# A change to a kernel

A Trainium2 kernel in raw Bass. Each change is traced through the code before it is run; then its result is given, and at the end why.

## The inputs

The reference program's inputs, by name, type and shape:

~~~text
x: float32 [8, 512, 512]
ctx_1024: float32 [8, 512, 512]
fside_1x16xSxS2_0: float32 [1, 16, 512, 512]
mask_Bx1xSxS2_ik1: int32 [8, 1, 512, 512]
L0_xattn_Wq: float32 [512, 512]
L0_xattn_bq: float32 [512]
L0_xattn_Wk: float32 [512, 512]
L0_xattn_bk: float32 [512]
L0_xattn_Wv: float32 [512, 512]
L0_xattn_bv: float32 [512]
L0_xattn_Wo: float32 [512, 512]
L0_xattn_bo: float32 [512]
L0_ffn_W1: float32 [2048, 512]
L0_ffn_W2: float32 [512, 2048]
L0_ffn_ln_g: float32 [512]
L0_ffn_ln_b: float32 [512]
L0_ffn_router_W: float32 [256, 512]
L0_ffn_router_b: float32 [256]
L0_ffn_raw_U: float32 [256, 512]
L0_ffn_raw_V: float32 [256, 512]
L0_ffn_gamma: float32 [1, 1, 512]
~~~

## The kernel

This version passes the check below. Parts that the changes do not touch are left out, as marked.

~~~python
from contextlib import ExitStack
import concourse.bass as bass
from concourse import mybir
P = 128
F32 = mybir.dt.float32
F32R = mybir.dt.float32r
I32 = mybir.dt.int32
ALU = mybir.AluOpType
ACT = mybir.ActivationFunctionType
AX_X = mybir.AxisListType.X
PASSES = ((0, 0), (0, 1), (1, 0))
B, S, D, H = 8, 512, 512, 16
DK = D // H
NT = S // P
NC = D // P
HG = P // DK
FF = 2048
NF = FF // P
NB = 256
NL = NB // P
LN_EPS = 1e-5
UNIT_EPS = 1e-6
TAU = 10.0
MASKED = 1.0e9
QSCALE = -1.0 / float(DK) ** 0.5
def build(nc, x, ctxT, bias, mask, WqT, bq, WkT, bk, WvT, bv, WoT, bo, W1T, W2T,
          ln_g, ln_b, rWT, rb, rawU, rawV, gamma, out):
    q_d, k_d = (nc.dram_tensor(n, (NC * B, P, S), F32, kind="Internal").ap() for n in ("q_d", "k_d"))
    v_d = nc.dram_tensor("v_d", (NC * B, S, P), F32, kind="Internal").ap()
    pos_d = nc.dram_tensor("pos_d", (B, S, S), F32, kind="Internal").ap()
    att_d = nc.dram_tensor("att_d", (NC * B, P, S), F32, kind="Internal").ap()
    wo_d = nc.dram_tensor("wo_d", (2, P, NC * D), F32, kind="Internal").ap()
    wf_d = nc.dram_tensor("wf_d", (NF, P, 4, D), F32, kind="Internal").ap()
    with ExitStack() as top:
        ident = top.enter_context(nc.sbuf_tensor("ident", [P, P], F32))
        ones = top.enter_context(nc.sbuf_tensor("ones", [P, P], F32))
        neg_half = top.enter_context(nc.sbuf_tensor("neg_half", [P, NT], F32))
# ... lines 38 to 43 left out
class Ahead:
    def __init__(self, nc, stack):
        def sb(name, shape):
            return stack.enter_context(nc.sbuf_tensor("h_" + name, shape, F32))
        self.q, self.k = sb("q", [P, NT, S]), sb("k", [P, NT, S])
        self.pos = sb("pos", [P, NT, S])
        self.bias = sb("bias", [P, HG, S])
        self.qk_in = [stack.enter_context(nc.semaphore(f"h_qk_in{n}")) for n in range(NT)]
        self.bias_in = [stack.enter_context(nc.semaphore(f"h_bias_in{n}")) for n in range(NT)]
        self.pos_in, self.q_out, self.wf_out = (
            stack.enter_context(nc.semaphore("h_" + n)) for n in ("pos_in", "q_out", "wf_out"))
class Kept:
    def __init__(self, nc, stack):
        def sb(name, shape, dt=F32):
            return stack.enter_context(nc.sbuf_tensor("k_" + name, shape, dt))
        self.wo = [sb("wo_h", [P, NC, D], F32R), sb("wo_l", [P, NC, D], F32R)]
        self.az = sb("az", [P, NT, D])
        self.x1 = sb("x1", [P, 2, NT, D])
        self.bo_r = sb("bo_r", [P, D])
        self.wo_in, self.lat_in, self.bo_in, self.x_in, self.att_in, self.xb_done = (
            stack.enter_context(nc.semaphore("k_" + n))
            for n in ("wo_in", "lat_in", "bo_in", "x_in", "att_in", "xb_done"))
def tokens(ap):
    return ap.rearrange("(t p) n -> p t n", p=P)
def need(eng, semaphore, count):
    if not isinstance(count, int) or count > 0:
        eng.wait_ge(semaphore, count)
def gate(eng, passed):
    eng.sem_inc(passed, 1)
def behind(g, j, lag, steps, rounds):
    if j - lag >= 0:
        return None if isinstance(g, int) and g == rounds else (g, j - lag)
    return None if isinstance(g, int) and g == 0 else (g - 1, j - lag + steps)
def walk_rounds(eng, step, last, steps, rounds):
    for g in range(rounds):
        for j in range(steps):
            step(g, j, True)
    for j in range(last):
        step(rounds, j, False)
def project(nc, ident, ones, neg_half, x, ctxT, mask, WqT, bq, WkT, bk, WvT, bv, W1T, W2T,
            q_d, k_d, v_d, pos_d, wf_d, bias, WoT, wo_d, ahead):
    NPJ = 3 * NC
    NPB = 4
    with ExitStack() as ctx:
        def sb(name, shape, dt=F32):
            return ctx.enter_context(nc.sbuf_tensor("p_" + name, shape, dt))
        def sem(name):
            return ctx.enter_context(nc.semaphore("p_" + name))
# ... lines 92 to 116 left out
        ps_t = ctx.enter_context(nc.psum_tensor("p_ps_t", [P, NC, S], F32))
        ps_j = ctx.enter_context(nc.psum_tensor("p_ps_j", [P, NPB, D], F32))
# ... lines 119 to 138 left out
        K_AT, V_AT, Q_AT = 0, NC, NC + NT
        NVQ = NT + NC
        staging = ((2, m_raw[:, :, :].bitcast(F32), vw_in, WvT), (0, pos[:, :, :], qw_in, WqT))
        def walk(eng, body):
            for b in range(B):
                body(b, b < B - 1)
# ... lines 145 to 147 left out
            def load_weight(n):
                _, raw, loaded, source = staging[n]
                sp.dma_start(raw, tokens(source)).then_inc(loaded, 16)
# ... lines 151 to 155 left out
            def load_x(b):
                sp.dma_start(x_raw[:, :, :], tokens(x[b])).then_inc(x_in, 16)
            def load_c(b):
                sp.dma_start(c_raw[:, :, :], tokens(ctxT[b])).then_inc(c_in, 16)
            def load_m(b):
                sp.dma_start(m_raw[:, :, :], tokens(mask[b])).then_inc(m_in, 16)
            def store_qk(b, src, dst, out):
                sp.dma_start(dst.rearrange("(c b) p n -> b p c n", c=NC)[b], src[:, :, :]).then_inc(out, 16)
            def load_ff(b):
                for f in range(2):
                    sp.dma_start(wf[:, f, 0, :].rearrange("p (c n) -> p c n", c=NC),
                                 W1T.rearrange("(c p) (f n) -> f p c n", p=P, n=P)[2 * b + f]).then_inc(wf_in, 16)
                    sp.dma_start(wf[:, f, 1, :], W2T.rearrange("(f p) n -> f p n", p=P)[2 * b + f]).then_inc(wf_in, 16)
            def store_ff(b):
                for f in range(2):
                    sp.dma_start(wf_d[2 * b + f][:, 0:2, :], wf_h[:, f, :, :].bitcast(F32)).then_inc(wf_out, 16)
                    sp.dma_start(wf_d[2 * b + f][:, 2:4, :], wf_l[:, f, :, :].bitcast(F32)).then_inc(wf_out, 16)
            def store_wo():
                for n, part in enumerate((wf_h, wf_l)):
                    sp.dma_start(wo_d[n], part[:, :, :, :].rearrange("p f i n -> p (f i n)").bitcast(F32)) \
                        .then_inc(wo_out, 16)
# ... lines 177 to 236 left out
            load_weight(1)
            sp.wait_ge(w_low, 1)
            load_m(0)
            sp.dma_start(wf[:, :, :, :].rearrange("p f i n -> p (f i) n"), tokens(WoT)).then_inc(wo_in, 16)
            walk(sp, body)
            sp.wait_ge(pos_out, 16 * (B + 1))
            sp.wait_ge(k_out, 16 * (B + 1))
            sp.wait_ge(v_out, 16 * NC * (B + 1))
        @block.gpsimd
        def _(pool):
            pool.memset(ident[:, :], 0.0).then_inc(consts_zeroed, 1)
            pool.memset(ones[:, :], 1.0).then_inc(consts_made, 1)
            pool.memset(neg_half[:, :], -0.5).then_inc(consts_made, 1)
            pool.wait_ge(consts_zeroed, 1)
            pool.affine_select(out=ident[:, :], in_=ident[:, :], compare_op=ALU.not_equal, fill=1.0, base=0,
                               pattern=[[-1, P]], channel_multiplier=1).then_inc(consts_made, 1)
            pool.wait_ge(consts_made, 3)
            def body(b, more):
                pool.wait_ge(var_done, b + 1)
                pool.tensor_tensor(out=rstd[:, :], in0=var_e[:, :], in1=neg_half[:, :], op=ALU.pow) \
                    .then_inc(rstd_done, 1)
                if b == 0:
                    pool.wait_ge(wo_high, 1)
                    pool.tensor_tensor(out=wf_l[:, :, :, :], in0=wf[:, :, :, :], in1=wf_h[:, :, :, :].bitcast(F32),
                                       op=ALU.subtract).then_inc(wo_low, 1)
                pool.wait_ge(wf_high, b + 1)
                if b == 0:
                    pool.wait_ge(wo_out, 32)
                pool.tensor_tensor(out=wf_l[:, :, :, :], in0=wf[:, :, :, :], in1=wf_h[:, :, :, :].bitcast(F32),
                                   op=ALU.subtract).then_inc(wf_low, 1)
            walk(pool, body)
        @block.vector
        def _(dve):
            dve.sem_inc(bank_free, NPB)
            def weight_low(k):
                n, raw, _, _ = staging[k]
                dve.wait_ge(w_high, k + 1)
                dve.tensor_tensor(out=w_l[n][:, :, :], in0=raw, in1=w_h[n][:, :, :].bitcast(F32),
                                  op=ALU.subtract).then_inc(w_low, 1)
            def context_low(b):
                dve.wait_ge(cT_high, b)
                dve.tensor_tensor(out=cT_l[:, :, :], in0=c_raw[:, :, :], in1=cT_h[:, :, :].bitcast(F32),
                                  op=ALU.subtract).then_inc(cT_low, 1)
            def body(b, more):
                dve.wait_ge(x_in, 16 * b + 16)
                for t in range(NT):
                    dve.bn_stats(stats[:, t, :], x_raw[:, t, :]).then_inc(stats_done, 1)
                dve.wait_ge(stats_done, NT * (b + 1))
                gate(dve, passed)
                for t in range(NT):
                    dve.bn_aggr(mv[:, t, :], stats[:, t, :]).then_inc(mv_done, 1)
                dve.wait_ge(mv_done, NT * (b + 1))
                dve.tensor_scalar(var_e[:, :], mv[:, :, 1], LN_EPS, None, ALU.add).then_inc(var_done, 1)
                dve.wait_ge(rstd_done, b + 1)
                for t in range(NT):
                    dve.tensor_scalar(xn[:, t, :], x_raw[:, t, :], mv[:, t, 0:1], rstd[:, t:t + 1],
                                      ALU.subtract, ALU.mult).then_inc(xn_done, 1)
                if b == 0:
                    weight_low(0)
                for c in range(NC):
                    dve.wait_ge(xT_high, NC * b + c + 1)
                    dve.tensor_tensor(out=xT_l[:, c, :], in0=ps_t[:, c, :], in1=xT_h[:, c, :].bitcast(F32),
                                      op=ALU.subtract).then_inc(xT_low, 1)
                if b == 0:
                    weight_low(1)
                    dve.wait_ge(w_low, 2)
                dve.wait_ge(m_in, 16 * b + 16)
                dve.wait_ge(pos_out, 16 * (b + 1))
                dve.tensor_scalar(pos[:, :, :], m_raw[:, :, :], 0.0, MASKED, ALU.is_equal, ALU.mult) \
                    .then_inc(pos_done, 1)
                dve.wait_ge(pos_done, b + 1)
                dve.tensor_reduce(pos_min[:, :], pos[:, :, :], AX_X, ALU.min).then_inc(min_done, 1)
                dve.wait_ge(min_done, b + 1)
                dve.tensor_scalar(q_fac[:, :], pos_min[:, :], 0.0, None, ALU.is_equal).then_inc(fac_done, 1)
                dve.wait_ge(fac_done, b + 1)
                for t in range(NT):
                    dve.tensor_scalar(fac_diag[:, t, :], ident[:, :], q_fac[:, t:t + 1], None, ALU.mult) \
                        .then_inc(diag_done, 1)
                for t in range(NT):
                    n = V_AT + t
                    dve.wait_ge(projected, NPJ * b + n + 1)
                    if t == 0:
                        dve.wait_ge(v_out, 16 * NC * (b + 1))
                    dve.tensor_tensor(out=v_s[:, t, :], in0=ps_j[:, n % NPB, :], in1=bv_r[:, :], op=ALU.add) \
                        .then_inc(bank_free, 1)
                if more:
                    context_low(b + 1)
                dve.wait_ge(fac_row_done, b + 1)
                for c in range(NC):
                    n = Q_AT + c
                    dve.wait_ge(projected, NPJ * b + n + 1)
                    if c == 0:
                        dve.wait_ge(q_out, 16 * (b + 1))
                    dve.scalar_tensor_tensor(out=q_s[:, c, :], in0=ps_j[:, n % NPB, :], scalar=bq_c[:, c:c + 1],
                                             in1=fac_row[:, :], op0=ALU.add, op1=ALU.mult) \
                        .then_inc(bank_free, 1)
            for c in range(NC):
                dve.wait_ge(piece_high, 2 * c + 1)
                dve.tensor_tensor(out=w_l[1][:, c, :], in0=xn[:, c, :], in1=w_h[1][:, c, :].bitcast(F32),
                                  op=ALU.subtract).then_inc(piece_low, 1)
                dve.wait_ge(piece_high, 2 * c + 2)
                dve.tensor_tensor(out=cT_l[:, c, :], in0=c_raw[:, c, :], in1=cT_h[:, c, :].bitcast(F32),
                                  op=ALU.subtract).then_inc(piece_low, 1)
            dve.wait_ge(consts_made, 3)
            dve.tensor_copy(ones_r[:, :], ones[:, :]).then_inc(diag_done, 1)
            dve.wait_ge(small_in, 48)
            walk(dve, body)
        @block.scalar
        def _(act):
            def weight_high(k):
                n, raw, loaded, _ = staging[k]
                act.wait_ge(loaded, 16)
                act.activation(w_h[n][:, :, :], raw, ACT.Copy).then_inc(w_high, 1)
            def context_high(b):
                act.wait_ge(c_in, 16 * b)
                act.activation(cT_h[:, :, :], c_raw[:, :, :], ACT.Copy).then_inc(cT_high, 1)
            def body(b, more):
                if b == 0:
                    weight_high(0)
                act.wait_ge(k_out, 16 * (b + 1))
                for c in range(NC):
                    n = K_AT + c
                    act.wait_ge(projected, NPJ * b + n + 1)
                    act.activation(k_s[:, c, :], ps_j[:, n % NPB, :], ACT.Identity, bias=bk_c[:, c:c + 1]) \
                        .then_inc(k_done, 1)
                for c in range(NC):
                    act.wait_ge(x_turned, NC * b + c + 1)
                    act.activation(xT_h[:, c, :], ps_t[:, c, :], ACT.Copy).then_inc(xT_high, 1)
                if b == 0:
                    weight_high(1)
                    act.wait_ge(wo_in, 16)
                    act.activation(wf_h[:, :, :, :], wf[:, :, :, :], ACT.Copy).then_inc(wo_high, 1)
                if more:
                    act.wait_ge(projected, NPJ * b + V_AT + NT)
                    context_high(b + 1)
                act.wait_ge(fac_turned, b + 1)
                act.activation(fac_row[:, :], ps_t[:, 0, :], ACT.Copy, scale=QSCALE).then_inc(fac_row_done, 1)
                act.wait_ge(wf_in, 64 * (b + 1))
                act.wait_ge(wf_out, 64 * (b + 1))
                act.wait_ge(wo_out, 32)
                act.activation(wf_h[:, :, :, :], wf[:, :, :, :], ACT.Copy).then_inc(wf_high, 1)
            for c in range(NC):
                act.wait_ge(piece_in[c], 32)
                act.activation(w_h[1][:, c, :], xn[:, c, :], ACT.Copy).then_inc(piece_high, 1)
                act.activation(cT_h[:, c, :], c_raw[:, c, :], ACT.Copy).then_inc(piece_high, 1)
            act.wait_ge(small_in, 48)
            walk(act, body)
        @block.tensor
        def _(pe):
            pe.wait_ge(consts_made, 3)
            def body(b, more):
                def product(n, pairs):
                    if n < V_AT:
                        pe.wait_ge(bank_free, NVQ * b + n + 1)
                    elif n < Q_AT:
                        pe.wait_ge(k_done, NC * b + n - V_AT + 1)
                    else:
                        pe.wait_ge(bank_free, NPB + NVQ * b + n - Q_AT + 1)
                    for k, (w, m) in enumerate(pairs):
                        if b == 0 and n == K_AT and k % len(PASSES) == 0:
                            pe.wait_ge(piece_low, 2 * (k // len(PASSES)) + 2)
                        last = pe.matmul(ps_j[:, n % NPB, :], w, m, start=k == 0, stop=k == len(pairs) - 1)
                    last.then_inc(projected, 1)
                def features(w, a, c):
                    cs = slice(c * P, (c + 1) * P)
                    return [(w[m][:, k, cs], a[n][:, k, :]) for k in range(NC) for m, n in PASSES]
                need(pe, cT_low, b)
                for c in range(NC):
                    product(K_AT + c, features((w_h[1], w_l[1]), (cT_h, cT_l), c))
                pe.wait_ge(xn_done, NT * (b + 1))
                for c in range(NC):
                    if c == 0:
                        need(pe, fac_row_done, b)
                    for t in range(NT):
                        last = pe.transpose(ps_t[:, c, t * P:(t + 1) * P], xn[:, t, c * P:(c + 1) * P],
                                            ident[:, :])
                    last.then_inc(x_turned, 1)
                pe.wait_ge(w_low, 1)
                for t in range(NT):
                    ts = slice(t * P, (t + 1) * P)
                    product(V_AT + t, [(a[:, k, ts], w[:, k, :]) for k in range(NC)
                                       for a, w in ((cT_h, w_h[2]), (cT_h, w_l[2]), (cT_l, w_h[2]))])
                pe.wait_ge(diag_done, NT * (b + 1) + 1)
                pe.wait_ge(xT_low, NC * b + 1)
                pe.matmul(ps_t[:, 0, :], ones_r[:, :], fac_diag[:, :, :].rearrange("p t n -> p (t n)"),
                          start=True, stop=True).then_inc(fac_turned, 1)
                pe.wait_ge(w_low, 2)
                pe.wait_ge(xT_low, NC * (b + 1))
                for c in range(NC):
                    product(Q_AT + c, features((w_h[0], w_l[0]), (xT_h, xT_l), c))
            walk(pe, body)
def attend(nc, ident, bias, q_d, k_d, v_d, pos_d, att_d, x, wo_d, bo, rawU, rawV, kept, ahead):
    NG = 4
    GQ = NT
    QR = NG * GQ
    TR = QR * HG
    ROUNDS = NC * B // NG
    NN = 4
    HALF = S // 2
    BANK = (0, 1, 0, 2)
    DVE_NBM = (1, 3, 5, 7, 9, 11)
    with ExitStack() as ctx:
        def sb(name, shape, dt=F32):
            return ctx.enter_context(nc.sbuf_tensor("a_" + name, shape, dt))
        def sem(name):
            return ctx.enter_context(nc.semaphore("a_" + name))
        q, k = ahead.q, ahead.k
        v = sb("v", [P, NG, NT, P])
        pos_more = sb("pos", [P, NG - 1, NT, S])
        bias_more = sb("bias_t", [P, HG, NT - 1, S])
        t_s = sb("t_s", [P, NN, HG, S])
        nmax = sb("nmax", [P, NN, HG])
        pT = sb("pT", [P, 2, HG, NT, HALF])
        total = sb("total", [P, 2, 2, HG])
        rinv = sb("rinv", [P, 2, 2, HG, 1])
        r_cols = sb("r_cols", [P, 2, 2, HG, DK])
        r_rows = sb("r_rows", [P, 2, HALF])
        y = sb("y", [P, 2, S])
        ps_s = ctx.enter_context(nc.psum_tensor("a_ps_s", [P, HG, S], F32))
        ps_t = ctx.enter_context(nc.psum_tensor("a_ps_t", [P, 3, S], F32))
        ps_o = ctx.enter_context(nc.psum_tensor("a_ps_o", [P, HALF], F32))
        qk_in = ahead.qk_in
        v_in = [sem(f"v_in{n}") for n in range(NG)]
        pos_in = [ahead.pos_in] + [sem(f"pos_in{n}") for n in range(1, NG)]
        bias_in = [sem(f"bias_in{t}") for t in range(NT)]
        nbm_pool, nbm_dve = sem("nbm_pool"), sem("nbm_dve")
        scored, summed, exped, turned = sem("scored"), sem("summed"), sem("exped"), sem("turned")
        kept_act, kept_dve, weighed = sem("kept_act"), sem("kept_dve"), sem("weighed")
        inverted, cols_spread = sem("inverted"), sem("cols_spread")
        rows_turned, rows_kept = sem("rows_turned"), sem("rows_kept")
        y_done = sem("y_done")
        y_out = [sem("y_out0"), sem("y_out1")]
        passed = sem("passed")
        def pos_rows(j, qt, end):
            return ahead.pos[:, qt:end, :] if j == 0 else pos_more[:, j - 1, qt:end, :]
        def bias_rows(i, end, qt):
            return ahead.bias[:, i:end, :] if qt == 0 else bias_more[:, i:end, qt - 1, :]
        def wait_bias(eng, hg, qt):
            eng.wait_ge(*((ahead.bias_in[qt], 16) if hg == 0 else (bias_in[qt], 16 * hg)))
        def lagged(g, j, lag):
            return behind(g, j, lag, QR, ROUNDS)
        def half_end(g, j, lag):
            at = lagged(g, j, lag)
            return at if at and at[1] % 2 == 1 else None
        def group(at):
            return NG * at[0] + at[1] // GQ
        def walk(eng, step, last):
            walk_rounds(eng, step, last, QR, ROUNDS)
        def quad(at):
            return QR * at[0] + at[1]
        def half(at):
            return QR // 2 * at[0] + at[1] // 2
        def nbm_by_dve(j, i):
            return i == HG - 1 and j in DVE_NBM
        def count(owns, at, i):
            own = sum(owns(jj, ii) for jj in range(QR) for ii in range(HG))
            here = sum(owns(jj, ii) for jj in range(at[1] + 1) for ii in range(HG if jj < at[1] else i + 1))
            return own * at[0] + here
        def tiles(at):
            return HG * (QR * at[0] + at[1])
        block = ctx.enter_context(nc.Block())
        @block.sync
        def _(sp):
            def load_pos(g, j):
                sp.dma_start(pos_rows(j, 0, NT), tokens(pos_d[g % (B // NG) * NG + j])).then_inc(pos_in[j], 16)
            def load_qk(g, j):
                sp.dma_start(q[:, j, :], q_d[NG * g + j]).then_inc(qk_in[j], 16)
                sp.dma_start(k[:, j, :], k_d[NG * g + j]).then_inc(qk_in[j], 16)
            def load_v(g, j):
                sp.dma_start(v[:, j, :, :], tokens(v_d[NG * g + j])).then_inc(v_in[j], 16)
            def store(n, j):
                sp.wait_ge(y_done, 2 * n + 2)
                sp.dma_start(att_d[n], y[:, j % 2, :]).then_inc(y_out[j % 2], 16)
            def before(g, j):
                return (g, j - 1) if j else (g - 1, NG - 1)
            sp.sem_inc(y_out[0], 16)
            sp.sem_inc(y_out[1], 16)
            for qt in range(1, NT):
                sp.dma_start(bias_rows(0, HG, qt), bias[0, 0:HG, qt * P:(qt + 1) * P, :].rearrange("h p n -> p h n")) \
                    .then_inc(ahead.bias_in[qt], 16)
                if qt == 1:
                    load_v(0, 0)
            for j in range(1, NG):
                load_pos(0, j)
                load_v(0, j)
            sp.wait_ge(ahead.q_out, 16 * (B + NC))
            sp.wait_ge(ahead.wf_out, 64 * (B + 1))
            def round_of(g, first):
                for j in range(NG):
                    sp.wait_ge(summed, TR * g + HG * GQ * (j + 1))
                    load_pos(g + 1, j)
                    load_qk(g + 1, j)
                    if not (first and j == 0):
                        pg, pj = before(g, j)
                        n = NG * pg + pj
                        sp.wait_ge(weighed, 2 * NT * (n + 1))
                        load_v(pg + 1, pj)
                        store(n, pj)
            for n in range(2):
                sp.dma_start(kept.wo[n][:, :, :].rearrange("p c n -> p (c n)").bitcast(F32), wo_d[n]).then_inc(kept.wo_in, 16)
            sp.dma_start(kept.x1[:, 0, :, :], tokens(x[0])).then_inc(kept.x_in, 16)
            sp.dma_start(kept.x1[:, 1, 0:NL, :], tokens(rawU)).then_inc(kept.lat_in, 16)
            sp.dma_start(kept.x1[:, 1, NL:2 * NL, :], tokens(rawV)).then_inc(kept.lat_in, 16)
            sp.dma_start(kept.bo_r[:, :], bo.rearrange("(a n) -> a n", a=1).broadcast_to([P, D])).then_inc(kept.bo_in, 16)
            round_of(0, True)
            for g in range(1, ROUNDS - 1):
                round_of(g, False)
            sp.wait_ge(weighed, 2 * NT * NG * (ROUNDS - 1))
            load_v(ROUNDS - 1, NG - 1)
            store(NG * (ROUNDS - 1) - 1, NG - 1)
            first_last = (NC - 1) * B
            sp.wait_ge(y_out[0], 16 * (first_last // 2 + 2))
            sp.dma_start(kept.az[:, :, :], att_d.rearrange("(c b) p n -> b p c n", c=NC)[0]).then_inc(kept.att_in, 16)
            for j in range(NG):
                store(NG * (ROUNDS - 1) + j, j)
            for n in range(2):
                sp.wait_ge(y_out[n], 16 * (NC * B // 2 + 1))
        @block.gpsimd
        def _(pool):
            def load_bias(hg, qt):
                rows = slice(qt * P, (qt + 1) * P)
                pool.dma_start(bias_rows(0, HG, qt), bias[0, hg * HG:(hg + 1) * HG, rows, :].rearrange("h p n -> p h n")) \
                    .then_inc(bias_in[qt], 16)
            def step(hg, g, j, half):
                b, qt = j // GQ, j % GQ
                if qt == 0:
                    pool.wait_ge(pos_in[b], 16 * g + 16)
                if half == 0 and b == 0:
                    wait_bias(pool, hg, qt)
                n = HG - nbm_by_dve(j, HG - 1)
                for first, end in ((0, n),) if g + j else ((i, i + 1) for i in range(n)):
                    pool.wait_ge(turned, tiles((g, j)) + end)
                    pool.tensor_tensor(out=t_s[:, j % NN, first:end, :],
                                       in0=pos_rows(b, qt, qt + 1).broadcast_to([P, end - first, S]),
                                       in1=bias_rows(first, end, qt), op=ALU.subtract).then_inc(nbm_pool, end - first)
            halves = B // NG
            for hg in range(NC):
                for half in range(halves):
                    g = hg * halves + half
                    for j in range(QR):
                        step(hg, g, j, half)
                        if hg < NC - 1 and half == halves - 1 and j >= QR - GQ:
                            pool.wait_ge(nbm_pool, count(lambda j, i: not nbm_by_dve(j, i), (g, j), HG - 1))
                            load_bias(hg + 1, j % GQ)
            pool.wait_ge(kept.x_in, 16)
            pool.wait_ge(kept.bo_in, 16)
            for t in range(NT):
                pool.tensor_tensor(out=kept.x1[:, 0, t, :], in0=kept.x1[:, 0, t, :], in1=kept.bo_r[:, :], op=ALU.add) \
                    .then_inc(kept.xb_done, 1)
        @block.tensor
        def _(pe):
            pe.sem_inc(turned, NN * HG)
            def step(g, j, more):
                if more:
                    b, qt = j // GQ, j % GQ
                    if qt == 0:
                        pe.wait_ge(qk_in[b], 32 * g + 32)
                    if at := lagged(g, j, 1):
                        pe.wait_ge(summed, tiles(at) + HG)
                    if at := half_end(g, j, 3):
                        pe.wait_ge(rows_kept, half(at) + 1)
                    for i in range(HG):
                        rows = slice(i * DK, (i + 1) * DK)
                        pe.matmul(ps_s[:, i, :], q[rows, b, qt * P:(qt + 1) * P], k[rows, b, :],
                                  start=True, stop=True).then_inc(scored, 1)
                def turn(at, i):
                    if i == 0:
                        need(pe, kept_act, 2 * quad(at))
                    elif i == 2:
                        pe.wait_ge(kept_act, 2 * quad(at) + 1)
                    else:
                        need(pe, kept_dve, 2 * quad(at) - 2 + (i + 1) // 2)
                    pe.wait_ge(exped, tiles(at) + i + 1)
                    for kt in range(NT):
                        last = pe.transpose(ps_t[:, BANK[i], kt * P:(kt + 1) * P],
                                            t_s[:, at[1] % NN, i, kt * P:(kt + 1) * P], ident[:, :])
                    last.then_inc(turned, 1)
                def weigh(at, kt):
                    b, h = at[1] // GQ, at[1] % GQ // 2
                    if kt == 0:
                        if h == 0:
                            pe.wait_ge(v_in[b], 16 * at[0] + 16)
                        need(pe, y_done, half(at))
                        pe.wait_ge(kept_dve, 2 * quad(at) + 2)
                        pe.wait_ge(kept_act, 2 * quad(at) + 2)
                    for i in range(HG):
                        rows = slice(i * DK, (i + 1) * DK)
                        last = pe.matmul(ps_o[rows, :], v[:, b, kt, rows],
                                         pT[:, h, i, kt, :], start=kt == 0, stop=kt == NT - 1)
                    last.then_inc(weighed, 1)
                def spread(at):
                    pe.wait_ge(cols_spread, half(at) + 1)
                    pe.wait_ge(summed, tiles((g, j)) + 1 if more else TR * ROUNDS)
                    for n in range(2):
                        last = pe.transpose(ps_s[:, 0, n * P:(n + 1) * P],
                                            r_cols[:, at[1] // 2 % 2, n, :, :].rearrange("p h k -> p (h k)"), ident[:, :])
                    last.then_inc(rows_turned, 1)
                at = lagged(g, j, 1)
                if at:
                    turn(at, 0)
                    turn(at, 1)
# ... lines 638 to 650 left out
        def keep_tile(at, i):
            j = at[1]
            return (pT[:, j % GQ // 2, i, :, j % 2 * P:(j % 2 + 1) * P],
                    ps_t[:, BANK[i], :].rearrange("p (k n) -> p k n", k=NT))
        def half_free(eng, at):
            if at[1] % 2 == 0:
                need(eng, weighed, 2 * NT * group(at) + NT * (at[1] % GQ // 2) - NT)
        @block.vector
        def _(dve):
            def take_bias(g, j):
                b, qt, i = j // GQ, j % GQ, HG - 1
                if b == 0:
                    wait_bias(dve, g // (B // NG), qt)
                dve.tensor_tensor(out=ps_s[:, i:i + 1, :], in0=ps_s[:, i:i + 1, :], in1=bias_rows(i, i + 1, qt), op=ALU.subtract) \
                    .then_inc(nbm_dve, 1)
                dve.wait_ge(pos_in[b], 16 * g + 16)
                dve.wait_ge(turned, tiles((g, j)) + i + 1)
                dve.wait_ge(nbm_dve, count(nbm_by_dve, (g, j), i))
            def row_min(g, j, i):
                dve.wait_ge(scored, tiles((g, j)) + i + 1)
                if nbm_by_dve(j, i):
                    take_bias(g, j)
                    added = pos_rows(j // GQ, j % GQ, j % GQ + 1)
                else:
                    dve.wait_ge(nbm_pool, count(lambda j, i: not nbm_by_dve(j, i), (g, j), i))
                    added = t_s[:, j % NN, i:i + 1, :]
                gate(dve, passed)
                dve.tensor_tensor_reduce(t_s[:, j % NN, i:i + 1, :], ps_s[:, i:i + 1, :], added, 1.0, 3.0e38,
                                         ALU.add, ALU.min, nmax[:, j % NN, i:i + 1]).then_inc(summed, 1)
            def keep(at, i):
                dve.wait_ge(turned, HG * NN + tiles(at) + i + 1)
                half_free(dve, at)
                dst, src = keep_tile(at, i)
                dve.tensor_copy(dst, src).then_inc(kept_dve, 1)
# ... lines 685 to 710 left out
            def keep(at, i):
                act.wait_ge(turned, HG * NN + tiles(at) + i + 1)
                half_free(act, at)
                dst, src = keep_tile(at, i)
                act.activation(dst, src, ACT.Copy).then_inc(kept_act, 1)
# ... lines 716 to 735 left out
def blend(nc, ident, ones, neg_half, x, att_d, ln_g, ln_b, rWT, rb, gamma, wf_d, kept, ahead, out):
    LAG = 2
    NG = 4
    NW = 4
    TURNS = NC + NL
    with ExitStack() as ctx:
        def sb(name, shape, dt=F32):
            return ctx.enter_context(nc.sbuf_tensor("n_" + name, shape, dt))
        def sem(name):
            return ctx.enter_context(nc.semaphore("n_" + name))
# ... lines 746 to 773 left out
        ps_m = ctx.enter_context(nc.psum_tensor("n_ps_m", [P, 2, S], F32))
        ps_h = ctx.enter_context(nc.psum_tensor("n_ps_h", [P, 2, S], F32))
        ps_y = ctx.enter_context(nc.psum_tensor("n_ps_y", [P, NT, D], F32))
# ... lines 777 to 803 left out
        ADD_AT = 5
        O_AT = (6, 7)
        Z_AT = 9
        R_AT = (10, 11, 12)
        FIRST_R = 2
        def h_step(b):
            return 6 if b == 0 else 1
        def att_halves(m):
            return [a[:, 1, :, :] for a in zT] if m == 0 else [a[:, :, :] for a in aT]
        def z_bank(m, c):
            return ps_y[:, c, :] if m == 0 else ps_m[:, c % 2, :]
        def walk(eng, body):
            for b in range(B):
                body(b, b % 2, b < B - 1)
        def block_before(b, f, lag):
            if f >= lag:
                return b, f - lag
            return None if isinstance(b, int) and b == 0 else (b - 1, f - lag + NF)
# ... lines 822 to 824 left out
            def row(v, n):
                return v.rearrange("(a n) -> a n", a=1).broadcast_to([P, n])
            def load_w1(slot, f):
                sp.dma_start(w1[:, slot, :, :, :].rearrange("p h c n -> p h (c n)").bitcast(F32),
                             wf_d[f][:, 0::2, :]).then_inc(w1_in[slot], 16)
            def load_w2(slot, f):
                sp.dma_start(w2[:, slot, :, :].bitcast(F32), wf_d[f][:, 1::2, :]).then_inc(w2_in[slot], 16)
            def load_att(b):
                sp.dma_start(az[:, :, :], att_d.rearrange("(c b) p n -> b p c n", c=NC)[b]).then_inc(att_in, 16)
            def load_x(b, p):
                sp.dma_start(x1[:, p, :, :], tokens(x[b])).then_inc(x_in, 16)
            def store(b, p):
                sp.wait_ge(y_done, NT * (b + 1))
                sp.dma_start(tokens(out[b]), x1[:, p, :, :]).then_inc(y_out, 16)
# ... lines 839 to 877 left out
            def add_bo(m, p, tiles):
                pool.wait_ge(x_in, 16 * m + 16)
                for t in tiles:
                    pool.tensor_tensor(out=x1[:, p, t, :], in0=x1[:, p, t, :], in1=bo_r[:, :], op=ALU.add) \
                        .then_inc(xb_done, 1)
# ... lines 883 to 897 left out
            def body(b, p, more):
                for f in range(NF):
                    n = NF * b + f
                    pool.wait_ge(g_high, n + 1)
                    pool.tensor_tensor(out=g_l[:, f % NG, :], in0=g_f[:, f % NG, :], in1=g_h[:, f % NG, :].bitcast(F32),
                                       op=ALU.subtract).then_inc(g_low, 1)
                    if more and b > 0 and f == ADD_AT:
                        add_bo(b + 1, 1 - p, range(NT))
                    if more and f == O_AT[1]:
                        roots(b + 1)
# ... lines 908 to 910 left out
            def split(n, hi, lo, src):
                dve.tensor_copy(hi, src).then_inc(w_high, 1)
                dve.wait_ge(w_high, n + 1)
                dve.tensor_tensor(out=lo, in0=src, in1=hi.bitcast(F32), op=ALU.subtract).then_inc(w_low, 1)
            def att_low(m):
                hi, lo = att_halves(m)
                for c in range(NC):
                    dve.wait_ge(a_high, NC * m + c + 1)
                    dve.tensor_tensor(out=lo[:, c, :], in0=az[:, c, :], in1=hi[:, c, :].bitcast(F32),
                                      op=ALU.subtract).then_inc(a_low, 1)
            def residual(m, p, tiles):
                for t in tiles:
                    dve.wait_ge(xb_done, NT * m + t + 1)
                    dve.wait_ge(o_ready, NT * m + t + 1)
                    mixed = ps_y[:, t, :] if m == 0 else ps_m[:, t % 2, :]
                    dve.tensor_tensor(out=x1[:, p, t, :], in0=mixed, in1=x1[:, p, t, :], op=ALU.add) \
                        .then_inc(o_read, 1)
                    dve.wait_ge(o_read, NT * m + t + 1)
                    dve.bn_stats(stats[:, t, :], x1[:, p, t, :]).then_inc(stats_done, 1)
            def moments(m):
                need(dve, vz_done, 4 * m)
                dve.wait_ge(stats_done, NT * (m + 1))
                gate(dve, passed)
                for t in range(NT):
                    dve.bn_aggr(mv[:, t, :], stats[:, t, :]).then_inc(mv_done, 1)
                dve.wait_ge(mv_done, NT * (m + 1))
                dve.tensor_scalar(var_e[:, :], mv[:, :, 1], LN_EPS, None, ALU.add).then_inc(var_done, 1)
            def normalise(m, p):
                dve.wait_ge(rstd_done, m + 1)
                for t in range(NT):
                    dve.tensor_scalar(az[:, t, :], x1[:, p, t, :], mv[:, t, 0:1], rstd[:, t:t + 1],
                                      ALU.subtract, ALU.mult).then_inc(z_done, 1)
            def low(n, src, dst, src_high):
                dve.wait_ge(t_high, n)
                dve.tensor_tensor(out=dst, in0=src, in1=src_high.bitcast(F32),
                                  op=ALU.subtract).then_inc(t_low, 1)
            def z_lows(m, p):
                for c in range(NC):
                    low(TURNS * m + c + 1, z_bank(m, c), zT[1][:, p, c, :], zT[0][:, p, c, :])
            def h_lows(m):
                for c in range(NL):
                    low(TURNS * m + NC + c + 1, ps_m[:, c % 2, :], hT[1][:, c, :], hT[0][:, c, :])
            def logits(m, t):
                if t == 0:
                    dve.wait_ge(vz_done, 4 * m + 4)
                dve.wait_ge(r_ready, NT * m + t + 1)
                dve.scalar_tensor_tensor(out=rc[:, t, :], in0=ps_m[:, t % 2, 0:NB], scalar=rs[:, t:t + 1],
                                         in1=r_row[:, :], op0=ALU.mult, op1=ALU.add).then_inc(r_read, 1)
            def clip(m):
                dve.wait_ge(r_read, NT * (m + 1))
                dve.tensor_scalar(rc[:, :, :], rc[:, :, :], -TAU, TAU, ALU.max, ALU.min).then_inc(clip_done, 1)
            def choose(m):
                dve.wait_ge(clip_done, m + 1)
                gate(dve, passed)
                for t in range(NT):
                    dve.max(top[:, t, :], rc[:, t, :]).then_inc(top_done, 1)
                dve.wait_ge(top_done, NT * (m + 1))
                gate(dve, passed)
                for t in range(NT):
                    dve.match_replace(sel[:, t, :], top[:, t, :], rc[:, t, :], -1.0e30).then_inc(rep_done, 1)
                dve.wait_ge(rep_done, NT * (m + 1))
                dve.tensor_tensor(out=sel[:, :, :], in0=sel[:, :, :], in1=rc[:, :, :], op=ALU.not_equal) \
                    .then_inc(sel_done, 1)
# ... lines 974 to 993 left out
            def gains(m):
                dve.wait_ge(dinv_done, 2 * m + 2)
                dve.wait_ge(tanh_done, m + 1)
                dve.tensor_tensor(out=coef[:, :], in0=coef[:, :], in1=tanh_s[:, :], op=ALU.mult).then_inc(coef_done, 1)
                dve.wait_ge(coef_done, m + 1)
                dve.wait_ge(hl_read, NT * (m + 1))
                for t in range(NT):
                    dve.scalar_tensor_tensor(out=hl[:, t, :], in0=sel[:, t, :], scalar=coef[:, t:t + 1],
                                             in1=hl[:, t, :], op0=ALU.mult, op1=ALU.mult).then_inc(hz_done, 1)
# ... lines 1003 to 1050 left out
            def evacuate(b, p):
                if b < B - 1:
                    dve.wait_ge(g_used, NF * (b + 1))
                for t in range(NT):
                    if b == B - 1:
                        dve.wait_ge(y_summed, t + 1)
                    dve.tensor_tensor(out=x1[:, p, t, :], in0=ps_y[:, t, :], in1=x1[:, p, t, :], op=ALU.add) \
                        .then_inc(y_done, 1)
# ... lines 1059 to 1114 left out
            def high(n, src, dst):
                act.wait_ge(turned, n)
                act.activation(dst, src, ACT.Copy).then_inc(t_high, 1)
            def z_highs(m, p):
                for c in range(NC):
                    high(TURNS * m + c + 1, z_bank(m, c), zT[0][:, p, c, :])
            def h_highs(m):
                need(act, lat_done, m)
                for c in range(NL):
                    high(TURNS * m + NC + c + 1, ps_m[:, c % 2, :], hT[0][:, c, :])
            def att_high(m):
                act.wait_ge(att_in, 16 * (m + 1))
                if m > 1:
                    act.wait_ge(o_ready, NT * m)
                for c in range(NC):
                    act.activation(att_halves(m)[0][:, c, :], az[:, c, :], ACT.Copy).then_inc(a_high, 1)
            def keep_lat(m, t):
                act.wait_ge(r_read, NT * m + t + 1)
                act.activation(hl[:, t, :], ps_m[:, t % 2, NB:2 * NB], ACT.Copy).then_inc(hl_read, 1)
            def soften(m):
                act.wait_ge(clip_done, m + 1)
                act.activation(u[:, :, :], rc[:, :, :], ACT.Abs).then_inc(abs_done, 1)
                act.wait_ge(abs_done, m + 1)
                act.activation(u[:, :, :], u[:, :, :], ACT.Exp, scale=-1.0).then_inc(u_done, 1)
                act.wait_ge(u_done, m + 1)
                act.activation(w[:, :, :], u[:, :, :], ACT.Identity, bias=1.0).then_inc(w_done, 1)
                act.activation(ln_w[:, :, :], u[:, :, :], ACT.Ln, bias=1.0).then_inc(ln_done, 1)
            def bound(m):
                act.wait_ge(sum_done, NT * (m + 1))
                act.activation(tanh_s[:, :], ssum[:, :], ACT.Tanh).then_inc(tanh_done, 1)
# ... lines 1145 to 1187 left out
            def turn(src, c, bank):
                for t in range(NT):
                    last = pe.transpose(bank[:, t * P:(t + 1) * P], src[:, t, c * P:(c + 1) * P], ident[:, :])
                last.then_inc(turned, 1)
            def sums(dst, a, w_, t, chunks, start=True, stop=True):
                passes = [(a[m][:, k, t * P:(t + 1) * P], w_[n][:, k, :]) for k in range(chunks) for m, n in PASSES]
                for n, (stationary, moving) in enumerate(passes):
                    last = pe.matmul(dst, stationary, moving, start=start and n == 0, stop=stop and n == len(passes) - 1)
                return last
            def project_out(m, t):
                if t < 2 and m > 1:
                    pe.wait_ge(t_low, TURNS * m - 1 + t)
                if t >= 2 and m > 0:
                    pe.wait_ge(o_read, NT * m + t - 1)
                for k in range(NC):
                    if t == 0:
                        pe.wait_ge(a_low, NC * m + k + 1)
                    last = sums(ps_y[:, t, :] if m == 0 else ps_m[:, t % 2, :],
                                [a[:, k:k + 1, :] for a in att_halves(m)], [w_[:, k:k + 1, :] for w_ in wo], t, 1,
                                k == 0, k == NC - 1)
                last.then_inc(o_ready, 1)
            def turn_z(m, c):
                if c == 0:
                    pe.wait_ge(z_done, NT * (m + 1))
                if m == 1 and c < 2:
                    pe.wait_ge(t_low, TURNS * m + c - 1)
                elif m > 1 and c < 2:
                    pe.wait_ge(o_read, NT * m + c + 3)
                elif m > 0:
                    pe.wait_ge(t_low, TURNS * m + c - 1)
                turn(az, c, z_bank(m, c))
            def route(m, p, t):
                if t == 0:
                    pe.wait_ge(t_low, TURNS * m + NC)
                    pe.wait_ge(w_low, 3)
                if m == 0 and t < 2:
                    pe.wait_ge(o_read, 2 * NT)
                if t >= 2:
                    pe.wait_ge(r_read, NT * m + t - 1)
                    pe.wait_ge(hl_read, NT * m + t - 1)
                sums(ps_m[:, t % 2, :], [z[:, p, :, :] for z in zT], ru, t, NC).then_inc(r_ready, 1)
            def turn_h(m, c):
                pe.wait_ge(hz_done, NT * (m + 1))
                turn(hl, c, ps_m[:, c, :])
# ... lines 1232 to 1256 left out
            def up(b, p, f):
                n = NF * b + f
                if f == 0:
                    pe.wait_ge(t_low, TURNS * b + NC)
                pe.wait_ge(w1_in[f % NW], 16 * (NF // NW * b + f // NW + 1))
                need(pe, gelu_done, n - 1)
                passes = [(w1[:, f % NW, i, k, :], zT[j][:, p, k, :]) for k in range(NC) for i, j in PASSES]
                for i, (stationary, moving) in enumerate(passes):
                    last = pe.matmul(ps_h[:, f % 2, :], stationary, moving, start=i == 0, stop=i == len(passes) - 1)
                last.then_inc(hidden, 1)
            def latent(b):
                pe.wait_ge(t_low, TURNS * (b + 1))
                pe.wait_ge(w_low, 4)
                for t in range(NT):
                    last = sums(ps_y[:, t, :], hT, vg, t, NL, False, False)
                last.then_inc(lat_done, 1)
# ... lines 1273 to 1330 left out
INPUTS = ("x", "ctxT", "bias", "mask", "WqT", "bq", "WkT", "bk", "WvT", "bv", "WoT", "bo", "W1T", "W2T",
          "ln_g", "ln_b", "rWT", "rb", "rawU", "rawV", "gamma")
def kernel(x, ctx_1024, fside_1x16xSxS2_0, mask_Bx1xSxS2_ik1, L0_xattn_Wq, L0_xattn_bq, L0_xattn_Wk, L0_xattn_bk,
# ... lines 1334 to 1350 left out
    for name in INPUTS:
        a = np.ascontiguousarray(given[name])
        arrays["in_" + name] = a
        aps.append(nc.dram_tensor("in_" + name, a.shape, mybir.dt.from_np(a.dtype), kind="ExternalInput").ap())
    out = nc.dram_tensor("out_x", (B, S, D), F32, kind="ExternalOutput").ap()
# ... lines 1356 to 1359 left out
~~~

## The check

Each version is built for the chip and then run in the instruction-level simulator with its race detector on. The run must end, and the outputs must be finite and agree with the reference within bounds. A version can fail by a data race, a semaphore race, a deadlock, NaN or inf, wrong values, a read of memory that it has not written, or a refusal by the build. The simulator fills memory that was never written with NaN and refuses most reads of bytes that still belong to an earlier tile.

## Change 1, to the kernel above

~~~diff
--- before.py
+++ after.py
@@ -434,7 +434,7 @@
     NN = 4
     HALF = S // 2
     BANK = (0, 1, 0, 2)
-    DVE_NBM = (1, 3, 5, 7, 9, 11)
+    DVE_NBM = (1, 5, 9, 13)
     with ExitStack() as ctx:
         def sb(name, shape, dt=F32):
             return ctx.enter_context(nc.sbuf_tensor("a_" + name, shape, dt))
~~~

### Trace

1. The only hunk alters `DVE_NBM` in `attend` from `(1, 3, 5, 7, 9, 11)` to `(1, 5, 9, 13)`. It feeds `nbm_by_dve(j, i)`, true for i = HG-1 = 3. It touches the work split between Pool and DVE, semaphores `nbm_pool` and `nbm_dve`, bank `ps_s[:, 3]`, the ring `t_s`, and reads of `bias_more`, `ahead.bias` and the pos rows. No shape changes.

2. Geometry: GQ = 4, QR = 16, ROUNDS = 32/4 = 8, halves = 2. New DVE quads are j = 1, 5, 9, 13, so b = 0, 1, 2, 3 and qt = 1 each time. Formerly b was 0, 1, 2 with qt 1 and 3. The new arrival is j = 13, in b = 3; j = 3, 7, 11 return to Pool.

3. Do the counts agree? Pool uses `n = HG - nbm_by_dve(j, HG - 1)` and increments by `end - first`. Per round it gives 64 - 4 = 60, and `count` computes `own` from the same predicate. At (g, j) = (0, 3) Pool now does all four tiles and waits `turned` >= 12 + 4 = 16, met by `pe.sem_inc(turned, NN * HG)`. At (1, 13) the Pool count is 60 + 49 + 3 = 112, and the DVE count is 4 + 4 = 8. Both sides match, so the counts cause no hang.

4. Is pos ready and kept for DVE at b = 3? `dve.wait_ge(pos_in[b], 16 * g + 16)` names `pos_in[3]`, which exists. The next `load_pos(g + 1, 3)` waits `summed` >= 64g + 64, after every `row_min` of the group. That closes for both engines.

5. Is the `ps_s[:, 3]` rewrite safe? `row_min` waits `scored` first, `take_bias` writes the bank, then `dve.wait_ge(nbm_dve, ...)` precedes the reduce. PE's next matmuls wait `summed` of the previous quad. Ordered. VectorE may read and write fp32 PSUM, and the second input is SBUF, so the operands are legal as well.

6. Did bias arrive? DVE waits `wait_bias(dve, g // 2, 1)` at j = 1 of each round, and its later quads use the same qt = 1. The dropped qt = 3 wait has no remaining DVE reader. Arrival is covered.

7. Is bias kept until DVE has read it? Pool, in the last half of each hg < 3, runs `load_bias(hg + 1, j % GQ)` after j = 12..15. That DMA writes `bias_rows(0, HG, qt)`, all four heads, including head 3. Its guard is `pool.wait_ge(nbm_pool, count(lambda j, i: not nbm_by_dve(j, i), (g, j), HG - 1))`, which counts Pool's own subtractions only.

8. Old table: DVE's last quads were 9 (qt 1) and 11 (qt 3). Pool at j = 13 waits for `turned` of quad 9, at j = 15 for quad 11. PE turns quad 9 only after `pe.wait_ge(summed, tiles(at) + HG)`, so the DVE reads were over. That lag of NN = 4 quads protected them.

9. New table, hg = 0, g = 1, j = 13. Pool waits `turned` >= 4*29 + 3 = 119. Less the initial 16 that is 103 turns, through quad 9 tile 2. It subtracts heads 0..2, waits `nbm_pool` >= 112, and issues `load_bias(1, 1)` into `bias_more[:, 0:4, 0, :]`. DVE's `take_bias(1, 13)` reads `bias_rows(3, 4, 1)`, the slice `bias_more[:, 3:4, 0, :]`.

10. hg = 0 needs care: `bias_rows` picks `ahead.bias` only for qt == 0, so qt = 1 is in `bias_more` for both accesses. The bytes coincide.

11. Does anything order that read before the DMA? Pool never waits on `nbm_dve`. `summed` or `turned` for quad 13 enter no Pool wait before the load; Pool can be up to four quads ahead of DVE. DVE's read waits only `scored` >= 120, which does not hold back the DMA. The reverse order is absent too: DVE has no bias wait at b = 3. The Trainium skill's architecture page says the engines run independently and synchronize only through semaphores, so the two accesses are unordered.

12. Other places: DVE's j = 1, 5, 9 reads finish before the load by step 8's chain (quad 9's turn follows all its sums). `bias_in[1]` waits at j = 1 precede the next increment by the same chain, so no semaphore race appears. The left-out part of `step` cannot add a wait to Pool, whose code is printed whole.

13. Weighing: the DMA write against DVE's read of bias head 3, qt 1, is unordered at g = 1, 3, 5. A late read would also yield the next head group's bias, but the missing order holds on every schedule and is met first. The forecast is a data race in SBUF.

Verdict before the run: it fails with a data race (chance of passing: 3 in 100).

### Result

The version failed with a data race.

~~~text
RaceCondition: Single-core race (core 0)
READ(a_bias_t) without proper synchronization with prior op WRITE(a_bias_t) that updates a_bias_in1 to 16, but this READ only waited on a_bias_in1 >= 0. The prior op is SDMA packets on SWDGE queue 0 (qPoolDynamic) engines 0,1,2,3,4,5,6,7,8,9,10,11,12,13,14,15 (#1 on engine 0).
Prior Instruction I-2881 :  PL DMACopy wait:S[a_nbm_pool]>=112 out=[dt.float32@a_bias_t_set:[[6144, 128], [1536, 4], [1, 512]]] in=[dt.float32@in_bias_set+1114112:[[512, 128], [262144, 4], [1, 512]]] queue=qPoolDynamic mode=Copy oob_is_err=True cce_op=AluOpType.bypass single_packet=False ant_dge_precooked=False  update:S[a_bias_in1]+=16
Current Instruction I-9200 : DVE TensorTensor wait:S[a_scored]>=120 out=[dt.float32@a_ps_s_set+1536:[[2048, 128], [1, 512]]] in=[dt.float32@a_ps_s_set+1536:[[2048, 128], [1, 512]], dt.float32@a_bias_t_set+4608:[[6144, 128], [1, 512]]] op=AluOpType.subtract  update:S[a_nbm_dve]++1
~~~

## Trying a fix

Steps 9 and 11 found this. The prior write is Pool's `load_bias(1, 1)`, waiting only for `nbm_pool` >= 112; the unordered read is DVE's `take_bias(1, 13)`, waiting `a_scored` >= 120. The DMA must also wait for DVE's subtraction, counted on `nbm_dve`: 8 here.

~~~diff
--- before.py
+++ after.py
@@ -578,4 +578,5 @@
                         if hg < NC - 1 and half == halves - 1 and j >= QR - GQ:
                             pool.wait_ge(nbm_pool, count(lambda j, i: not nbm_by_dve(j, i), (g, j), HG - 1))
+                            pool.wait_ge(nbm_dve, count(nbm_by_dve, (g, j), HG - 1))
                             load_bias(hg + 1, j % GQ)
             pool.wait_ge(kept.x_in, 16)
~~~

At g = 1 the waits are 7 at j = 12 and 8 from j = 13, so each DVE read of the slice precedes its DMA. The risk is a deadlock, but Pool has issued its quad 13 tiles before waiting, and DVE's subtraction needs nothing from Pool's quad 14. DVE waits for each `nbm_dve` increment before its next, so the added wait should bring no semaphore race. The left-out lines leave a small doubt. Chance of passing: 92 in 100.

The patched version passed the check.

The run confirms that the check passes with Pool's loads also waiting on `nbm_dve`; the patched version was not run on a chip. This cures the fault and keeps `(1, 5, 9, 13)`. It gives up Pool's lead over DVE at j = 13. The wait for 7 at j = 12 is more order than that load needs, since DVE reads no bias of qt 0. No other printed place needs the same wait.

## Why change 1 failed

The rule is that a reload must be ordered after the last read of each engine that reads the buffer, and a count of one engine's reads does not by itself cover another's. The code decides it. The protection before the change was the ring's lag alone. The Trainium skill's architecture page calls unsynchronized access by independent engines a real hazard, so a chip could subtract the next group's bias; not run.

The trace in hindsight. Steps 7 to 11 decided it, and they hold. The recurrence at g = 3 and 5 follows from the code but is not shown by the run. One detail of step 1 is too wide: the quads that change hands, 3, 7, 11 and 13, have qt 3 or 1, so no read of `ahead.bias` changes; nothing rests on it. Step 12 mentions the left-out part of `step`, but does not rest on it, since the Pool block is printed. The patched version passed, which agrees with those steps. The values that a late read would give stay unobserved.

To carry over. When tiles move from one engine to another, check for each buffer that is reloaded whether the reload's guard still covers the new reader's last read, including protection that came only from a ring's lag of a few steps.
